# Batch loops of four engine queues unrolled, with layer-3 rows read in place and bookkeeping semaphores dropped

A Trainium2 kernel in raw Bass, reviewed for correctness before it was run.

## The reference

~~~python
import numpy as np
import jax
import jax.numpy as jnp
def _softmax(x, axis=-1):
    return jax.nn.softmax(x, axis=axis)
def _gelu(x):
    return jax.nn.gelu(x, approximate=True)
def _silu(x):
    return jax.nn.silu(x)
def _sigmoid(x):
    return jax.nn.sigmoid(x)
def _layernorm(x, axis=-1, eps=1e-05):
    m = jnp.mean(x, axis=axis, keepdims=True)
    v = jnp.var(x, axis=axis, keepdims=True)
    return (x - m) / jnp.sqrt(v + eps)
def _scatter_add(tgt, idx, src, axis=0):
    return tgt.at[idx].add(src)
def _segment_sum(src, seg, n):
    return jax.ops.segment_sum(src, seg, n)
kernel_name = 'mk_cond_resid_d4_seqx_r4_ff8993'
def setup_inputs(seed: int=0):
    np.random.seed(seed)
    _w = jnp.asarray
    def _rec_inputs():
        import jax
        import jax.numpy as jnp
        _rk = jax.random.key(seed)
        x = -0.000125 + 0.9999 * jax.random.normal(jax.random.fold_in(_rk, 1), (4, 512, 256), jnp.float32)
        _lenS = 512 - jax.random.randint(jax.random.fold_in(_rk, 7), (4,), 0, max(1, 512 // 4) + 1, jnp.int32)
        _lenS2 = 512 - jax.random.randint(jax.random.fold_in(_rk, 8), (4,), 0, max(1, 512 // 4) + 1, jnp.int32)
        cond_512 = 0.0061147 + 1.02565 * jax.random.normal(jax.random.fold_in(_rk, 11), (4, 128), jnp.float32)
        return (x, cond_512)
    x, cond_512 = _rec_inputs()
    def _L0_cond_setup():
        import jax, jax.numpy as jnp
        import numpy as np
        B, S, D, H, C = (8, 1024, 256, 64, 128)
        INIT_RANGE = 0.01
        key = jax.random.key(seed)
        ks = jax.random.split(key, 6)
        return {'hidden_states': jax.random.normal(ks[0], (B, S, D), dtype=jnp.float32), 'conditions': jax.random.normal(ks[1], (B, C), dtype=jnp.float32), 'down_project': jax.random.normal(ks[2], (D, H), dtype=jnp.float32) * INIT_RANGE, 'down_gamma': jax.random.normal(ks[3], (C, H), dtype=jnp.float32), 'down_beta': jnp.zeros((C, H), dtype=jnp.float32), 'up_project': jax.random.normal(ks[4], (H, D), dtype=jnp.float32) * INIT_RANGE, 'up_gamma': jax.random.normal(ks[5], (C, D), dtype=jnp.float32), 'up_beta': jnp.zeros((C, D), dtype=jnp.float32)}
    _L0_cond_all = _L0_cond_setup()
    _L0_cond_in = {k: v for k, v in _L0_cond_all.items() if k in ('down_project', 'down_gamma', 'down_beta', 'up_project', 'up_gamma', 'up_beta')}
    del _L0_cond_all
    def _L1_cond_setup():
        import jax, jax.numpy as jnp
        import numpy as np
        W_DIM = 128
        CLAMP = 256.0
        key = jax.random.key(seed)
        ks = jax.random.split(key, 6)
        B, L, C = (8, 2048, 256)
        return {'x': jax.random.normal(ks[0], (B, L, C), dtype=jnp.float32), 'w': jax.random.normal(ks[1], (B, W_DIM), dtype=jnp.float32), 'weight': jax.random.normal(ks[2], (C, C), dtype=jnp.float32), 'bias': jax.random.normal(ks[3], (C,), dtype=jnp.float32), 'affine_w': jax.random.normal(ks[4], (C, W_DIM), dtype=jnp.float32), 'affine_b': jnp.ones((C,), dtype=jnp.float32)}
    _L1_cond_all = _L1_cond_setup()
    _L1_cond_in = {k: v for k, v in _L1_cond_all.items() if k in ('weight', 'bias', 'affine_w', 'affine_b')}
    del _L1_cond_all
    def _L2_cond_setup():
        import jax, jax.numpy as jnp
        import numpy as np
        import math
        HEAD_NUM = 16
        EPS = 1e-08
        def modulated_linear(x, s, aff_w, aff_b, w, b):
            style = s @ aff_w.T + aff_b
            w_mod = w[None, :, :] * style[:, None, :]
            demod = jax.lax.rsqrt(jnp.sum(w_mod * w_mod, axis=2) + EPS)
            w_mod = w_mod * demod[:, :, None]
            return jnp.einsum('bni,boi->bno', x, w_mod) + b
        key = jax.random.key(seed)
        ks = jax.random.split(key, 6)
        B, N, F, S = (8, 256, 256, 128)
        return {'x': jax.random.normal(ks[0], (B, N, F), dtype=jnp.float32), 's': jax.random.normal(ks[1], (B, S), dtype=jnp.float32), 'k_aff_w': jax.random.normal(ks[2], (F, S), dtype=jnp.float32) * 0.02, 'k_aff_b': jnp.ones((F,), dtype=jnp.float32), 'k_w': jax.random.normal(ks[3], (F, F), dtype=jnp.float32) * 0.02, 'k_b': jnp.zeros((F,), dtype=jnp.float32), 'o_aff_w': jax.random.normal(ks[4], (F, S), dtype=jnp.float32) * 0.02, 'o_aff_b': jnp.ones((F,), dtype=jnp.float32), 'o_w': jax.random.normal(ks[5], (F, F), dtype=jnp.float32) * 0.02, 'o_b': jnp.zeros((F,), dtype=jnp.float32)}
    _L2_cond_all = _L2_cond_setup()
    _L2_cond_in = {k: v for k, v in _L2_cond_all.items() if k in ('k_aff_w', 'k_aff_b', 'k_w', 'k_b', 'o_aff_w', 'o_aff_b', 'o_w', 'o_b')}
    del _L2_cond_all
    def _L3_cond_setup():
        import jax, jax.numpy as jnp
        import numpy as np
        IN_DIM = 256
        OUT_DIM = 256
        MU_DIM = 128
        K = 30
        key = jax.random.key(seed)
        k1, k2, k3, k4, k5 = jax.random.split(key, 5)
        B, S = (16, 512)
        x = jax.random.normal(k1, (B, S, IN_DIM), dtype=jnp.float32)
        mu = jax.random.normal(k2, (B, MU_DIM), dtype=jnp.float32)
        W_dec = jax.random.normal(k3, (MU_DIM, (IN_DIM + 1) * K), dtype=jnp.float32) / np.sqrt(MU_DIM)
        b_dec = jax.random.normal(k4, ((IN_DIM + 1) * K,), dtype=jnp.float32) * 0.01
        V = jax.random.normal(k5, (K, OUT_DIM), dtype=jnp.float32) / np.sqrt(K)
        return {'x': x, 'mu': mu, 'W_dec': W_dec, 'b_dec': b_dec, 'V': V}
    _L3_cond_all = _L3_cond_setup()
    _L3_cond_in = {k: v for k, v in _L3_cond_all.items() if k in ('W_dec', 'b_dec', 'V')}
    del _L3_cond_all
    return {'x': x, 'cond_512': cond_512, 'L0_cond_down_project': _L0_cond_in['down_project'], 'L0_cond_down_gamma': _L0_cond_in['down_gamma'], 'L0_cond_down_beta': _L0_cond_in['down_beta'], 'L0_cond_up_project': _L0_cond_in['up_project'], 'L0_cond_up_gamma': _L0_cond_in['up_gamma'], 'L0_cond_up_beta': _L0_cond_in['up_beta'], 'L1_cond_weight': _L1_cond_in['weight'], 'L1_cond_bias': _L1_cond_in['bias'], 'L1_cond_affine_w': _L1_cond_in['affine_w'], 'L1_cond_affine_b': _L1_cond_in['affine_b'], 'L2_cond_k_aff_w': _L2_cond_in['k_aff_w'], 'L2_cond_k_aff_b': _L2_cond_in['k_aff_b'], 'L2_cond_k_w': _L2_cond_in['k_w'], 'L2_cond_k_b': _L2_cond_in['k_b'], 'L2_cond_o_aff_w': _L2_cond_in['o_aff_w'], 'L2_cond_o_aff_b': _L2_cond_in['o_aff_b'], 'L2_cond_o_w': _L2_cond_in['o_w'], 'L2_cond_o_b': _L2_cond_in['o_b'], 'L3_cond_W_dec': _L3_cond_in['W_dec'], 'L3_cond_b_dec': _L3_cond_in['b_dec'], 'L3_cond_V': _L3_cond_in['V']}
def reference(x, cond_512, L0_cond_down_project, L0_cond_down_gamma, L0_cond_down_beta, L0_cond_up_project, L0_cond_up_gamma, L0_cond_up_beta, L1_cond_weight, L1_cond_bias, L1_cond_affine_w, L1_cond_affine_b, L2_cond_k_aff_w, L2_cond_k_aff_b, L2_cond_k_w, L2_cond_k_b, L2_cond_o_aff_w, L2_cond_o_aff_b, L2_cond_o_w, L2_cond_o_b, L3_cond_W_dec, L3_cond_b_dec, L3_cond_V):
    import jax
    import jax.numpy as jnp
    def _L0_cond_ref(hidden_states, conditions, down_project, down_gamma, down_beta, up_project, up_gamma, up_beta):
        import jax, jax.numpy as jnp
        import numpy as np
        B, S, D, H, C = (8, 1024, 256, 64, 128)
        INIT_RANGE = 0.01
        dg = conditions @ down_gamma
        db = conditions @ down_beta
        ug = conditions @ up_gamma
        ub = conditions @ up_beta
        w_down = down_project[None, :, :] * dg[:, None, :] + db[:, None, :]
        down = jnp.einsum('bsd,bdh->bsh', hidden_states, w_down)
        act = jax.nn.relu(down)
        w_up = up_project[None, :, :] * ug[:, None, :] + ub[:, None, :]
        up = jnp.einsum('bsh,bhd->bsd', act, w_up)
        return up + hidden_states
    def _L1_cond_ref(x, w, weight, bias, affine_w, affine_b):
        import jax, jax.numpy as jnp
        import numpy as np
        W_DIM = 128
        CLAMP = 256.0
        B, L, C = x.shape
        gain = 1.0 / np.sqrt(W_DIM).astype(np.float32)
        styles = w @ (affine_w * gain).T + affine_b
        ws = weight[None, :, :] * styles[:, None, :]
        dcoefs = jax.lax.rsqrt(jnp.sum(ws * ws, axis=2) + 1e-08)
        xm = x * styles[:, None, :]
        y = jnp.einsum('blc,oc->blo', xm, weight)
        y = y * dcoefs[:, None, :]
        y = jnp.clip(y + bias, -CLAMP, CLAMP)
        return y
    def _L2_cond_ref(x, s, k_aff_w, k_aff_b, k_w, k_b, o_aff_w, o_aff_b, o_w, o_b):
        import jax, jax.numpy as jnp
        import numpy as np
        import math
        HEAD_NUM = 16
        EPS = 1e-08
        def modulated_linear(x, s, aff_w, aff_b, w, b):
            style = s @ aff_w.T + aff_b
            w_mod = w[None, :, :] * style[:, None, :]
            demod = jax.lax.rsqrt(jnp.sum(w_mod * w_mod, axis=2) + EPS)
            w_mod = w_mod * demod[:, :, None]
            return jnp.einsum('bni,boi->bno', x, w_mod) + b
        B, N, F = x.shape
        H = HEAD_NUM
        D = F // H
        kx = modulated_linear(x, s, k_aff_w, k_aff_b, k_w, k_b)
        kx = kx.reshape(B, N, H, D)
        q = k = v = kx
        scores = jnp.einsum('bnhd,bnjd->bnhj', q, k) / math.sqrt(D)
        A = jax.nn.softmax(scores, axis=-1)
        out = jnp.einsum('bnhj,bnjd->bnhd', A, v).reshape(B, N, F)
        out = modulated_linear(out, s, o_aff_w, o_aff_b, o_w, o_b)
        return out
    def _L3_cond_ref(x, mu, W_dec, b_dec, V):
        import jax, jax.numpy as jnp
        import numpy as np
        IN_DIM = 256
        OUT_DIM = 256
        MU_DIM = 128
        K = 30
        B = mu.shape[0]
        U = (mu @ W_dec + b_dec).reshape(B, IN_DIM + 1, K)
        param = jnp.einsum('bik,kj->bij', U, V)
        weight = param[:, :-1, :]
        bias = param[:, -1, :]
        out = jnp.einsum('bsd,bde->bse', x, weight)
        out = out + bias[:, None, :]
        return out
    x = x + _L0_cond_ref(x, cond_512, L0_cond_down_project, L0_cond_down_gamma, L0_cond_down_beta, L0_cond_up_project, L0_cond_up_gamma, L0_cond_up_beta)
    x = x + _L1_cond_ref(x, cond_512, L1_cond_weight, L1_cond_bias, L1_cond_affine_w, L1_cond_affine_b)
    x = x + _L2_cond_ref(x, cond_512, L2_cond_k_aff_w, L2_cond_k_aff_b, L2_cond_k_w, L2_cond_k_b, L2_cond_o_aff_w, L2_cond_o_aff_b, L2_cond_o_w, L2_cond_o_b)
    x = x + _L3_cond_ref(x, cond_512, L3_cond_W_dec, L3_cond_b_dec, L3_cond_V)
    return x
_drawn_inputs = setup_inputs
def setup_inputs(seed=0):
    import zlib
    import numpy as np
    out = dict(_drawn_inputs(seed))
    spreads = {'L0_cond_down_beta': (0.0, 0.1),
     'L0_cond_up_beta': (0.0, 0.1),
     'L1_cond_affine_b': (1.0, 0.2),
     'L2_cond_k_aff_b': (1.0, 0.2),
     'L2_cond_k_b': (0.0, 2.0),
     'L2_cond_o_aff_b': (1.0, 0.2),
     'L2_cond_o_b': (0.0, 2.0)}
    factors = {'L1_cond_bias': 29.354, 'L3_cond_b_dec': 6.616}
    for name, (base, spread) in spreads.items():
        noise = np.random.default_rng([zlib.crc32(name.encode()), seed]).standard_normal(out[name].shape)
        drawn = base * np.exp(spread * noise) if base else spread * noise
        out[name] = jnp.asarray(drawn.astype(out[name].dtype))
    for name, factor in factors.items():
        out[name] = (out[name] * factor).astype(out[name].dtype)
    return out
~~~

## The kernel before

This version passed the check below.

~~~python
import numpy as np
import concourse.bass as bass
from concourse import mybir
B, S, D, C = 4, 512, 256, 128
HID = 64
NH, HD = 16, 16
RANK = 30
P = 128
NC_ = D // P
TILES = 2
TOK = S // TILES
U = 2
STRIP = 32
G = P // STRIP
PL = STRIP // 2
MOD = 3
CHUNK = 2 * D
NCH = RANK // 2
GAIN = float(1.0 / np.sqrt(C).astype(np.float32))
EPS = 1e-8
CLAMP = 256.0
PAR = {}
_at = 0
for _n, _w in (("cond", B), ("affb", MOD * NC_), ("outb", 2 * NC_), ("aff", MOD * D),
               ("down", NC_ * HID), ("gbdown", 2 * HID), ("gbup", 2 * D), ("up", D)):
    PAR[_n] = slice(_at, _at + _w)
    _at += _w
PARW = _at
CONSTW = 3 * P + U
def cond_resid_kernel(nc, xT, params, weights, kb, wdec, wdecb, bdec, vmat, consts, outT):
    f32 = mybir.dt.float32
    ALU = mybir.AluOpType
    ACT = mybir.ActivationFunctionType
    AX = mybir.AxisListType
    from contextlib import ExitStack
    ctx = ExitStack()
    with ctx:
        def sb(name, shape):
            return ctx.enter_context(nc.sbuf_tensor(name, shape, f32))
        def sem(name):
            return ctx.enter_context(nc.semaphore(name))
        par = sb("par", [P, PARW])
        w_raw = sb("w_raw", [P, MOD, NC_, D])
        w_sq = sb("w_sq", [P, MOD, NC_, D])
        kb_b = sb("kb_b", [P, NH, HD])
        wdec_sb = sb("wdec_sb", [P, RANK, D])
        wdecb_sb = sb("wdecb_sb", [P, RANK])
        bdec_sb = sb("bdec_sb", [RANK, D + 1])
        v_sb = sb("v_sb", [RANK, D])
        con = sb("con", [P, CONSTW])
        x_sb = sb("x_sb", [P, B, NC_, S])
        cond_b = sb("cond_b", [P, B, P])
        cond_z = sb("cond_z", [P, STRIP])
        style = sb("style", [P, MOD, NC_, B])
        style_sq = sb("style_sq", [P, MOD, NC_, B])
        ksq_b = sb("ksq_b", [P, NC_, B, P])
        var = sb("var", [P, B * D + 2 * NC_ * B])
        root = sb("root", [P, B * D + 2 * NC_ * B])
        dem = sb("dem", [P, B * D + 2 * NC_ * B])
        dem_k = dem[:, 0:B * D].rearrange("p (b o) -> p b o", b=B)
        dem_1o = dem[:, B * D:].rearrange("p (l c b) -> p l c b", l=2, c=NC_)
        gb_down = sb("gb_down", [P, B, 2, HID])
        gb_up = sb("gb_up", [HID, B, 2, D])
        urow = sb("urow", [P, 4, 2, D])
        u_sb = sb("u_sb", [RANK, B, D])
        ub_sb = sb("ub_sb", [RANK, B])
        u_cur = sb("u_cur", [RANK, D])
        bias3 = sb("bias3", [P, NC_, B])
        w_down = sb("w_down", [P, NC_, HID])
        w_up = sb("w_up", [HID, D])
        w_l1 = sb("w_l1", [P, NC_, D])
        w_k = sb("w_k", [P, NC_, D])
        w_o = sb("w_o", [P, NC_, D])
        w_3 = sb("w_3", [P, NC_, D])
        hid = sb("hid", [HID, S])
        x0 = sb("x0", [P, NC_, S])
        y1 = sb("y1", [P, NC_, S])
        x1 = sb("x1", [P, NC_, S])
        x1b = sb("x1b", [P, NC_, S])
        x2 = sb("x2", [P, NC_, S])
        att = sb("att", [P, NC_, S])
        res = sb("res", [P, NC_, S])
        kx = [sb(f"kx{t}", [P, U, NH, HD]) for t in range(TILES)]
        kT = [sb(f"kT{t}", [P, NH, STRIP]) for t in range(TILES)]
        kTz = [sb(f"kTz{t}", [P, U, NH, STRIP]) for t in range(TILES)]
        vT = [sb(f"vT{t}", [P, HD, STRIP]) for t in range(TILES)]
        sc = sb("sc", [P, U * NH, STRIP])
        mx = sb("mx", [P, U * NH])
        sh = sb("sh", [P, U * NH, NH])
        ex = sb("ex", [P, U * NH, NH])
        zs = sb("zs", [P, U * NH])
        rz = sb("rz", [P, U * NH])
        pn = sb("pn", [P, U * NH, NH])
        pT = sb("pT", [P, NH, STRIP])
        pTz = [sb(f"pTz{t}", [P, U, NH, STRIP]) for t in range(TILES)]
        ot = [sb(f"ot{t}", [P, U, STRIP, NH]) for t in range(TILES)]
        urow_d = nc.dram_tensor("urow_d", [B, 4, G, 2, D], f32, kind="Internal").ap()
        ps_s = ctx.enter_context(nc.psum_tensor("ps_s", [P, 2, U * NH, PL], f32))
        ps_o = ctx.enter_context(nc.psum_tensor("ps_o", [P, 2, U * HD, PL], f32))
        ps_p = ctx.enter_context(nc.psum_tensor("ps_p", [P, 2, S], f32))
        ps_q = ctx.enter_context(nc.psum_tensor("ps_q", [P, 2, S], f32))
        ident = con[:, P:2 * P]
        half = [con[:, 3 * P + u:3 * P + u + 1] for u in range(U)]
        cond = par[:, PAR["cond"]]
        affb = par[:, PAR["affb"]]
        outb = par[:, PAR["outb"]]
        aff = par[:, PAR["aff"]].rearrange("p (l i) -> p l i", l=MOD)
        wd_raw = par[:, PAR["down"]].rearrange("p (c h) -> p c h", c=NC_)
        gbd_raw = par[:, PAR["gbdown"]]
        gbu_raw = par[:, PAR["gbup"]]
        wu_raw = par[0:HID, PAR["up"]]
        S_par_in = sem("par_in")
        S_w_in = sem("w_in")
        S_kb_in = sem("kb_in")
        S_con_in = sem("con_in")
        S_dec_in = sem("dec_in")
        S_x_in = sem("x_in")
        S_out_dma = sem("out_dma")
        S_ur_out = sem("ur_out")
        S_ur_in = sem("ur_in")
        S_ones_in = sem("ones_in")
        S_zeroed = sem("zeroed")
        S_conds = sem("conds")
        S_style_ps = sem("style_ps")
        S_styled = sem("styled")
        S_squares = sem("squares")
        S_style_sqs = sem("style_sqs")
        S_var_ps = sem("var_ps")
        S_vars = sem("vars")
        S_roots = sem("roots")
        S_dems = sem("dems")
        S_newton = sem("newton")
        S_gbd_ps = sem("gbd_ps")
        S_gbd = sem("gbd")
        S_gbu_ps = sem("gbu_ps")
        S_gbu = sem("gbu")
        S_urow_ps = sem("urow_ps")
        S_urow_sb = sem("urow_sb")
        S_u_added = sem("u_added")
        S_ub_added = sem("ub_added")
        S_ub_ps = sem("ub_ps")
        S_b3_ps = sem("b3_ps")
        S_b3 = sem("b3")
        S_wdown_rdy = sem("wdown_rdy")
        S_wup_rdy = sem("wup_rdy")
        S_wl1_rdy = sem("wl1_rdy")
        S_wk_rdy = sem("wk_rdy")
        S_wo_rdy = sem("wo_rdy")
        S_w3_ps = sem("w3_ps")
        S_w3_rdy = sem("w3_rdy")
        S_wdown_scaled = sem("wdown_scaled")
        S_wup_scaled = sem("wup_scaled")
        S_wk_scaled = sem("wk_scaled")
        S_tile_go = sem("tile_go")
        S_u_cur = sem("u_cur")
        S_down_ps = sem("down_ps")
        S_hid_rdy = sem("hid_rdy")
        S_up_ps = sem("up_ps")
        S_x0_rdy = sem("x0_rdy")
        S_l1_ps = sem("l1_ps")
        S_y_rdy = sem("y_rdy")
        S_clipped = sem("clipped")
        S_x1_rdy = sem("x1_rdy")
        S_x1b_rdy = sem("x1b_rdy")
        S_k_ps = sem("k_ps")
        S_kx_rdy = sem("kx_rdy")
        S_kT_rdy = sem("kT_rdy")
        S_kTz_rdy = sem("kTz_rdy")
        S_vT_rdy = sem("vT_rdy")
        S_s_ps = sem("s_ps")
        S_sc_rdy = sem("sc_rdy")
        S_mx_rdy = sem("mx_rdy")
        S_sh_rdy = sem("sh_rdy")
        S_ex_rdy = sem("ex_rdy")
        S_zs_rdy = sem("zs_rdy")
        S_rz_rdy = sem("rz_rdy")
        S_pn_rdy = sem("pn_rdy")
        S_pT_rdy = sem("pT_rdy")
        S_pTz_rdy = sem("pTz_rdy")
        S_o_ps = sem("o_ps")
        S_ot_rdy = sem("ot_rdy")
        S_tr_ps = sem("tr_ps")
        S_att_rdy = sem("att_rdy")
        S_op_ps = sem("op_ps")
        S_x2_rdy = sem("x2_rdy")
        S_l3_ps = sem("l3_ps")
        S_res_rdy = sem("res_rdy")
        block = ctx.enter_context(nc.Block())
        @block.sync
        def _(sp):
            sp.dma_start(par[:], params).then_inc(S_par_in, 16)
            sp.dma_start(x_sb[:, 0], xT[:, 0]).then_inc(S_x_in, 16)
            sp.dma_start(wdec_sb[:], wdec).then_inc(S_dec_in, 16)
            sp.dma_start(wdecb_sb[:], wdecb).then_inc(S_dec_in, 16)
            sp.dma_start(bdec_sb[:], bdec).then_inc(S_dec_in, 16)
            sp.dma_start(v_sb[:], vmat).then_inc(S_dec_in, 16)
            for b in range(1, B):
                sp.wait_ge(S_x_in, 16 * b)
                sp.dma_start(x_sb[:, b], xT[:, b]).then_inc(S_x_in, 16)
            sp.wait_ge(S_urow_sb, 4)
            for g in range(G):
                slots = 4 if 3 * G + g < NCH else 3
                sp.dma_start(urow_d[:, 0:slots, g], urow[STRIP * g:STRIP * g + B, 0:slots]).then_inc(S_ur_out, 16)
            sp.wait_ge(S_ur_out, 16 * G)
            sp.dma_start(u_sb[:], urow_d.rearrange("b n g k i -> (n g k) b i")[0:RANK]).then_inc(S_ur_in, 16)
            with sp.Fori(0, B) as b:
                sp.wait_ge(S_res_rdy, 2 * b + 2)
                sp.dma_start(outT[:, b], res[:]).then_inc(S_out_dma, 16)
            sp.wait_ge(S_out_dma, 16 * B)
        @block.gpsimd
        def _(pool):
            def weights_down_up(b):
                pool.wait_ge(S_gbd, 1)
                pool.wait_ge(S_down_ps, b)
                gd = gb_down[:, b, 0:1].to_broadcast([P, NC_, HID])
                bd = gb_down[:, b, 1:2].to_broadcast([P, NC_, HID])
                pool.tensor_tensor(w_down[:], wd_raw, gd, ALU.mult).then_inc(S_wdown_scaled, 1)
                pool.wait_ge(S_wdown_scaled, b + 1)
                pool.tensor_tensor(w_down[:], w_down[:], bd, ALU.add).then_inc(S_wdown_rdy, 1)
                pool.wait_ge(S_gbu, b + 1)
                pool.wait_ge(S_up_ps, 2 * b)
                pool.tensor_tensor(w_up[:], wu_raw, gb_up[:, b, 0], ALU.mult).then_inc(S_wup_scaled, 1)
                pool.wait_ge(S_wup_scaled, b + 1)
                pool.tensor_tensor(w_up[:], w_up[:], gb_up[:, b, 1], ALU.add).then_inc(S_wup_rdy, 1)
            def weights_l1_k(b):
                pool.wait_ge(S_styled, 6)
                pool.wait_ge(S_l1_ps, 2 * b)
                for c in range(NC_):
                    pool.tensor_scalar(w_l1[:, c], w_raw[:, 0, c], style[:, 0, c, bass.ds(b, 1)], 1.0,
                                       ALU.mult, ALU.mult).then_inc(S_wl1_rdy, 1)
                pool.wait_ge(S_k_ps, 2 * b)
                pool.wait_ge(S_newton, 1)
                for c in range(NC_):
                    pool.tensor_scalar(w_k[:, c], w_raw[:, 1, c], style[:, 1, c, bass.ds(b, 1)], 1.0,
                                       ALU.mult, ALU.mult).then_inc(S_wk_scaled, 1)
                for c in range(NC_):
                    pool.wait_ge(S_wk_scaled, 2 * b + c + 1)
                    pool.tensor_tensor(w_k[:, c], w_k[:, c], dem_k[:, b], ALU.mult).then_inc(S_wk_rdy, 1)
            def weights_o(b):
                pool.wait_ge(S_op_ps, 2 * b)
                for c in range(NC_):
                    pool.tensor_scalar(w_o[:, c], w_raw[:, 2, c], style[:, 2, c, bass.ds(b, 1)], 1.0,
                                       ALU.mult, ALU.mult).then_inc(S_wo_rdy, 1)
            def hyper_rows(b):
                pool.wait_ge(S_w3_ps, b)
                pool.tensor_copy(u_cur[:], u_sb[:, b]).then_inc(S_u_cur, 1)
            def residual_bias(b):
                pool.wait_ge(S_x1_rdy, 2 * b + 2)
                pool.wait_ge(S_x2_rdy, 2 * b)
                for c in range(NC_):
                    pool.tensor_scalar(x1b[:, c], x1[:, c], outb[:, NC_ + c:NC_ + c + 1], 0.0,
                                       ALU.add, ALU.add).then_inc(S_x1b_rdy, 1)
            pool.wait_ge(S_par_in, 16)
            pool.wait_ge(S_w_in, 16)
            weights_down_up(0)
            weights_l1_k(0)
            pool.wait_ge(S_dec_in, 64)
            residual_bias(0)
            pool.wait_ge(S_ur_in, 16)
            pool.tensor_tensor(u_sb[:], u_sb[:], bdec_sb[:, 0:D].rearrange("k (o i) -> k o i", o=1).to_broadcast([RANK, B, D]),
                               ALU.add).then_inc(S_u_added, 1)
            pool.wait_ge(S_u_added, 1)
            def batch(b, nxt):
                hyper_rows(b)
                if nxt:
                    weights_down_up(b + 1)
                    weights_l1_k(b + 1)
                weights_o(b)
                if nxt:
                    residual_bias(b + 1)
            for b in range(B):
                batch(b, b + 1 < B)
        @block.scalar
        def _(act):
            act.dma_start(con[:], consts).then_inc(S_con_in, 16)
            act.dma_start(w_raw[:], weights).then_inc(S_w_in, 16)
            act.dma_start(kb_b[:], kb.to_broadcast([P, D]).rearrange("p (h d) -> p h d", h=NH)).then_inc(S_kb_in, 16)
            act.wait_ge(S_w_in, 16)
            nc.scalar.activation(w_sq[:], w_raw[:], ACT.Square).then_inc(S_squares, 1)
            for b in range(B):
                act.wait_ge(S_gbu_ps, b + 1)
                nc.scalar.activation(gb_up[:, b], ps_q[0:HID, b % 2].rearrange("h (g i) -> h g i", g=2), ACT.Copy).then_inc(S_gbu, 1)
            act.wait_ge(S_vars, 2)
            nc.scalar.activation(root[:], var[:], ACT.Sqrt).then_inc(S_roots, 1)
            def relu(b):
                act.wait_ge(S_down_ps, b + 1)
                act.wait_ge(S_up_ps, 2 * b)
                nc.scalar.activation(hid[:], ps_q[0:HID, 0], ACT.Relu).then_inc(S_hid_rdy, 1)
            def demodulate(b):
                for c in range(NC_):
                    act.wait_ge(S_l1_ps, 2 * b + c + 1)
                    act.wait_ge(S_x1_rdy, 2 * b)
                    nc.scalar.activation(y1[:, c], ps_q[:, c], ACT.Identity, bias=outb[:, c:c + 1],
                                         scale=dem_1o[:, 0, c, bass.ds(b, 1)]).then_inc(S_y_rdy, 1)
            def exponentials(b, t):
                act.wait_ge(S_sh_rdy, 2 * b + t + 1)
                act.wait_ge(S_pn_rdy, 2 * b + t)
                nc.scalar.activation(ex[:], sh[:], ACT.Exp, scale=HD ** -0.5).then_inc(S_ex_rdy, 1)
            def attention_copy(b):
                act.wait_ge(S_op_ps, 2 * b)
                for c in range(NC_):
                    act.wait_ge(S_tr_ps, 2 * b + c + 1)
                    nc.scalar.activation(att[:, c], ps_q[:, c], ACT.Copy).then_inc(S_att_rdy, 1)
            def result(b):
                act.wait_ge(S_b3, 1)
                act.wait_ge(S_out_dma, 16 * b)
                for c in range(NC_):
                    act.wait_ge(S_l3_ps, 2 * b + c + 1)
                    nc.scalar.activation(res[:, c], ps_q[:, c], ACT.Identity,
                                         bias=bias3[:, c, bass.ds(b, 1)]).then_inc(S_res_rdy, 1)
            relu(0)
            demodulate(0)
            for n in range(4):
                act.wait_ge(S_urow_ps, n + 1)
                src = (ps_s, ps_s, ps_o, ps_o)[n][:, n % 2].rearrange("p m l -> p (m l)")
                nc.scalar.activation(urow[:, n].rearrange("p k i -> p (k i)"), src, ACT.Copy).then_inc(S_urow_sb, 1)
            def batch(b, nxt):
                if nxt:
                    relu(b + 1)
                exponentials(b, 0)
                if nxt:
                    demodulate(b + 1)
                exponentials(b, 1)
                attention_copy(b)
                result(b)
            with act.Fori(0, B - 1) as b:
                batch(b, True)
            batch(B - 1, False)
        @block.vector
        def _(dve):
            v = nc.vector
            v.memset(ps_s[:], 0.0)
            v.memset(ps_o[:], 0.0).then_inc(S_zeroed, 1)
            v.memset(cond_z[:], 0.0).then_inc(S_zeroed, 1)
            dve.wait_ge(S_par_in, 16)
            dve.wait_ge(S_zeroed, 2)
            v.tensor_copy(cond_b[:], cond.rearrange("p (b o) -> p b o", o=1).to_broadcast([P, B, P])).then_inc(S_conds, 1)
            v.tensor_copy(cond_z[:, 0:B], cond).then_inc(S_conds, 1)
            dve.wait_ge(S_style_ps, 1)
            for l in range(MOD):
                for c in range(NC_):
                    n = l * NC_ + c
                    v.tensor_scalar(style[:, l, c], ps_p[:, 0, B * n:B * n + B], GAIN if l == 0 else 1.0,
                                    affb[:, n:n + 1], ALU.mult, ALU.add).then_inc(S_styled, 1)
            dve.wait_ge(S_styled, 6)
            v.tensor_tensor(style_sq[:], style[:], style[:], ALU.mult).then_inc(S_style_sqs, 1)
            dve.wait_ge(S_style_sqs, 1)
            v.tensor_copy(ksq_b[:], style_sq[:, 1].rearrange("p c (b o) -> p c b o", o=1).to_broadcast([P, NC_, B, P])).then_inc(S_style_sqs, 1)
            dve.wait_ge(S_gbd_ps, 1)
            v.tensor_copy(gb_down[:], ps_p[:, 1].rearrange("p (b g h) -> p b g h", b=B, g=2)).then_inc(S_gbd, 1)
            dve.wait_ge(S_var_ps, 1)
            v.tensor_scalar(var[:, 0:B * D], ps_o[:].rearrange("p b m l -> p (b m l)"), EPS, None, ALU.add).then_inc(S_vars, 1)
            v.tensor_scalar(var[:, B * D:], ps_p[:, 0, 64:64 + 2 * NC_ * B], EPS, None, ALU.add).then_inc(S_vars, 1)
            dve.wait_ge(S_roots, 1)
            v.reciprocal(dem[:], root[:]).then_inc(S_dems, 1)
            dve.wait_ge(S_dems, 1)
            v.tensor_tensor(root[:], dem[:], dem[:], ALU.mult).then_inc(S_dems, 1)
            dve.wait_ge(S_dems, 2)
            v.tensor_tensor(root[:], root[:], var[:], ALU.mult).then_inc(S_dems, 1)
            dve.wait_ge(S_dems, 3)
            v.tensor_scalar(root[:], root[:], -0.5, 1.5, ALU.mult, ALU.add).then_inc(S_dems, 1)
            dve.wait_ge(S_dems, 4)
            v.tensor_tensor(dem[:], dem[:], root[:], ALU.mult).then_inc(S_newton, 1)
            def layer0_residual(b):
                dve.wait_ge(S_x_in, 16 * b + 16)
                dve.wait_ge(S_l1_ps, 2 * b)
                for c in range(NC_):
                    dve.wait_ge(S_up_ps, 2 * b + c + 1)
                    v.scalar_tensor_tensor(x0[:, c], x_sb[:, b, c], 2.0, ps_p[:, c], ALU.mult, ALU.add).then_inc(S_x0_rdy, 1)
            def layer1_residual(b):
                dve.wait_ge(S_k_ps, 2 * b)
                dve.wait_ge(S_x1b_rdy, 2 * b)
                for c in range(NC_):
                    dve.wait_ge(S_y_rdy, 2 * b + c + 1)
                    v.tensor_scalar(y1[:, c], y1[:, c], -CLAMP, CLAMP, ALU.max, ALU.min).then_inc(S_clipped, 1)
                for c in range(NC_):
                    dve.wait_ge(S_clipped, 2 * b + c + 1)
                    v.tensor_tensor(x1[:, c], x0[:, c], y1[:, c], ALU.add).then_inc(S_x1_rdy, 1)
            def keys(b, t):
                n = 2 * b + t
                dve.wait_ge(S_k_ps, n + 1)
                dve.wait_ge(S_kb_in, 16)
                v.tensor_tensor(kx[t][:], ps_p[:, t].rearrange("p (u h d) -> p u h d", u=U, h=NH),
                                kb_b[:].rearrange("p (o h) d -> p o h d", o=1).to_broadcast([P, U, NH, HD]), ALU.add).then_inc(S_kx_rdy, 1)
                dve.wait_ge(S_kx_rdy, n + 1)
                dve.wait_ge(S_s_ps, 2 * b)
                v.transpose(kT[t][:], kx[t][:].rearrange("p u h d -> p h u d")).then_inc(S_kT_rdy, 1)
                dve.wait_ge(S_kT_rdy, n + 1)
                for u in range(U):
                    v.tensor_scalar(kTz[t][:, u], kT[t][:], half[u], None, ALU.mult).then_inc(S_kTz_rdy, 1)
            def values(b, t):
                n = 2 * b + t
                dve.wait_ge(S_o_ps, 2 * b)
                v.transpose(vT[t][:], kx[t][:].rearrange("p u j d -> p d u j")).then_inc(S_vT_rdy, 1)
            def softmax_shift(b, t):
                n = 2 * b + t
                dve.wait_ge(S_s_ps, n + 1)
                v.transpose(sc[:], ps_s[:].rearrange("p b m l -> p m b l")).then_inc(S_sc_rdy, 1)
                dve.wait_ge(S_sc_rdy, n + 1)
                v.reduce_max(mx[:], sc[:, :, 0:NH], AX.X).then_inc(S_mx_rdy, 1)
                dve.wait_ge(S_mx_rdy, n + 1)
                v.tensor_tensor(sh[:], sc[:, :, 0:NH],
                                mx[:].rearrange("p (m o) -> p m o", o=1).to_broadcast([P, U * NH, NH]),
                                ALU.subtract).then_inc(S_sh_rdy, 1)
            def softmax_norm(b, t):
                n = 2 * b + t
                dve.wait_ge(S_ex_rdy, n + 1)
                v.reduce_sum(zs[:], ex[:], AX.X).then_inc(S_zs_rdy, 1)
                dve.wait_ge(S_zs_rdy, n + 1)
                v.reciprocal(rz[:], zs[:]).then_inc(S_rz_rdy, 1)
                dve.wait_ge(S_rz_rdy, n + 1)
                v.tensor_tensor(pn[:], ex[:], rz[:].rearrange("p (m o) -> p m o", o=1).to_broadcast([P, U * NH, NH]),
                                ALU.mult).then_inc(S_pn_rdy, 1)
                dve.wait_ge(S_pn_rdy, n + 1)
                v.transpose(pT[:], pn[:].rearrange("p (u h) j -> p h u j", u=U)).then_inc(S_pT_rdy, 1)
                dve.wait_ge(S_pT_rdy, n + 1)
                dve.wait_ge(S_o_ps, 2 * b)
                for u in range(U):
                    v.tensor_scalar(pTz[t][:, u], pT[:], half[u], None, ALU.mult).then_inc(S_pTz_rdy, 1)
            def attention_out(b, t):
                n = 2 * b + t
                dve.wait_ge(S_o_ps, n + 1)
                dve.wait_ge(S_tr_ps, 2 * b)
                v.transpose(ot[t][:].rearrange("p u d h -> p u h d"),
                            ps_o[:].rearrange("p b m l -> p m b l")).then_inc(S_ot_rdy, 1)
            def layer3_weight(b):
                dve.wait_ge(S_l3_ps, 2 * b)
                dve.wait_ge(S_w3_ps, b + 1)
                for c in range(NC_):
                    eye = con[:, P * (1 - c):P * (1 - c) + D]
                    v.tensor_tensor(w_3[:, c], ps_q[:, 1, D * c:D * c + D], eye, ALU.add).then_inc(S_w3_rdy, 1)
            def layer2_residual(b):
                dve.wait_ge(S_x1b_rdy, 2 * b + 2)
                dve.wait_ge(S_l3_ps, 2 * b)
                for c in range(NC_):
                    dve.wait_ge(S_op_ps, 2 * b + c + 1)
                    v.scalar_tensor_tensor(x2[:, c], ps_p[:, c], dem_1o[:, 1, c, bass.ds(b, 1)], x1b[:, c],
                                           ALU.mult, ALU.add).then_inc(S_x2_rdy, 1)
            dve.wait_ge(S_con_in, 16)
            layer0_residual(0)
            layer1_residual(0)
            keys(0, 0)
            keys(0, 1)
            dve.wait_ge(S_ub_ps, 1)
            v.tensor_scalar(ub_sb[:], ps_q[0:RANK, 0, 0:B], bdec_sb[:, D:D + 1], None, ALU.add).then_inc(S_ub_added, 1)
            dve.wait_ge(S_b3_ps, 1)
            v.tensor_copy(bias3[:], ps_q[:, 0, 64:64 + NC_ * B].rearrange("p (c b) -> p c b", c=NC_)).then_inc(S_b3, 1)
            def batch(b, nxt):
                values(b, 0)
                values(b, 1)
                softmax_shift(b, 0)
                layer3_weight(b)
                softmax_norm(b, 0)
                if nxt:
                    layer0_residual(b + 1)
                softmax_shift(b, 1)
                softmax_norm(b, 1)
                if nxt:
                    layer1_residual(b + 1)
                attention_out(b, 0)
                if nxt:
                    keys(b + 1, 0)
                attention_out(b, 1)
                if nxt:
                    keys(b + 1, 1)
                layer2_residual(b)
            with dve.Fori(0, B - 1) as b:
                batch(b, True)
            batch(B - 1, False)
        @block.tensor
        def _(pe):
            mm = nc.tensor.matmul
            pe.wait_ge(S_par_in, 16)
            for l in range(MOD):
                for c in range(NC_):
                    n = l * NC_ + c
                    last = mm(ps_p[:, 0, B * n:B * n + B], aff[:, l, P * c:P * c + P], cond, start=True, stop=True)
            last.then_inc(S_style_ps, 1)
            pe.wait_ge(S_conds, 1)
            for b in range(B):
                last = mm(ps_p[:, 1, P * b:P * b + P], cond_b[:, b], gbd_raw, start=True, stop=True)
            last.then_inc(S_gbd_ps, 1)
            for b in range(B):
                if b >= 2:
                    pe.wait_ge(S_gbu, b - 1)
                mm(ps_q[0:HID, b % 2], cond_b[:, b, 0:HID], gbu_raw, start=True, stop=True).then_inc(S_gbu_ps, 1)
            pe.wait_ge(S_squares, 1)
            pe.wait_ge(S_style_sqs, 2)
            pe.wait_ge(S_zeroed, 1)
            for b in range(B):
                for c in range(NC_):
                    mm(ps_o[:].rearrange("p b m l -> p (b m l)")[:, D * b:D * b + D], ksq_b[:, c, b], w_sq[:, 1, c],
                       start=c == 0, stop=c == NC_ - 1)
            for i, l in enumerate((0, 2)):
                for h in range(NC_):
                    for c in range(NC_):
                        at = 64 + B * (NC_ * i + h)
                        last = mm(ps_p[:, 0, at:at + B], w_sq[:, l, c, P * h:P * h + P], style_sq[:, l, c],
                                  start=c == 0, stop=c == NC_ - 1)
            last.then_inc(S_var_ps, 1)
            def down(b, first=False):
                pe.wait_ge(S_x_in, 16 * b + 16)
                pe.wait_ge(S_wdown_rdy, b + 1)
                if first:
                    pe.wait_ge(S_gbu, B)
                else:
                    pe.wait_ge(S_res_rdy, 2 * (b - 1))
                for c in range(NC_):
                    last = mm(ps_q[0:HID, 0], w_down[:, c], x_sb[:, b, c], start=c == 0, stop=c == NC_ - 1)
                last.then_inc(S_down_ps, 1)
            def layer3_weight(b):
                pe.wait_ge(S_u_cur, b + 1)
                pe.wait_ge(S_res_rdy, 2 * b)
                for c in range(NC_):
                    last = mm(ps_q[:, 1, D * c:D * c + D], u_cur[:, P * c:P * c + P], v_sb[:], start=True, stop=True)
                last.then_inc(S_w3_ps, 1)
            def up(b, first=False):
                pe.wait_ge(S_hid_rdy, b + 1)
                pe.wait_ge(S_wup_rdy, b + 1)
                if first:
                    pe.wait_ge(S_vars, 2)
                else:
                    pe.wait_ge(S_x2_rdy, 2 * (b - 1))
                for c in range(NC_):
                    mm(ps_p[:, c], w_up[:, P * c:P * c + P], hid[:], start=True, stop=True).then_inc(S_up_ps, 1)
            def layer1(b):
                pe.wait_ge(S_wl1_rdy, 2 * b + 2)
                pe.wait_ge(S_x0_rdy, 2 * b + 2)
                pe.wait_ge(S_w3_rdy, 2 * b)
                for h in range(NC_):
                    for c in range(NC_):
                        last = mm(ps_q[:, h], w_l1[:, c, P * h:P * h + P], x0[:, c], start=c == 0, stop=c == NC_ - 1)
                    last.then_inc(S_l1_ps, 1)
            def keys(b, t):
                pe.wait_ge(S_wk_rdy, 2 * b + 2)
                pe.wait_ge(S_x1_rdy, 2 * b + 2)
                for u in range(U):
                    for c in range(NC_):
                        at = TOK * t + P * u
                        last = mm(ps_p[:, t, D * u:D * u + D], x1[:, c, at:at + P], w_k[:, c],
                                  start=c == 0, stop=c == NC_ - 1)
                last.then_inc(S_k_ps, 1)
            def scores(b, t):
                n = 2 * b + t
                pe.wait_ge(S_kTz_rdy, 2 * n + 2)
                pe.wait_ge(S_sc_rdy, n)
                pe.sem_inc(S_tile_go, 1)
                for p in range(STRIP):
                    for g in range(G):
                        r = slice(STRIP * g, STRIP * g + STRIP)
                        last = mm(ps_s[STRIP * g:STRIP * g + NH, p // PL, :, p % PL], kT[t][r, :, p],
                                  kTz[t][r, :, :, p], start=True, stop=True)
                last.then_inc(S_s_ps, 1)
            def attend(b, t):
                n = 2 * b + t
                pe.wait_ge(S_pTz_rdy, 2 * n + 2)
                pe.wait_ge(S_vT_rdy, n + 1)
                pe.wait_ge(S_ot_rdy, n)
                pe.sem_inc(S_tile_go, 1)
                for p in range(STRIP):
                    for g in range(G):
                        r = slice(STRIP * g, STRIP * g + STRIP)
                        last = mm(ps_o[STRIP * g:STRIP * g + HD, p // PL, :, p % PL], vT[t][r, :, p],
                                  pTz[t][r, :, :, p], start=True, stop=True)
                last.then_inc(S_o_ps, 1)
            def transposes(b, nxt):
                pe.wait_ge(S_ot_rdy, 2 * b + 2)
                if nxt:
                    pe.wait_ge(S_y_rdy, 2 * b + 4)
                else:
                    pe.wait_ge(S_w3_rdy, 2 * b + 2)
                for h in range(NC_):
                    for t in range(TILES):
                        for u in range(U):
                            at = TOK * t + P * u
                            d = HD // NC_ * h
                            last = nc.tensor.transpose(ps_q[:, h, at:at + P], ot[t][:, u, d:d + HD // NC_].rearrange("p d h -> p (d h)"), ident)
                    last.then_inc(S_tr_ps, 1)
            def layer2_out(b, nxt):
                pe.wait_ge(S_wo_rdy, 2 * b + 2)
                pe.wait_ge(S_att_rdy, 2 * b + 2)
                if nxt:
                    pe.wait_ge(S_kx_rdy, 2 * b + 4)
                for h in range(NC_):
                    for c in range(NC_):
                        last = mm(ps_p[:, h], w_o[:, c, P * h:P * h + P], att[:, c], start=c == 0, stop=c == NC_ - 1)
                    last.then_inc(S_op_ps, 1)
            def layer3(b):
                pe.wait_ge(S_w3_rdy, 2 * b + 2)
                pe.wait_ge(S_x2_rdy, 2 * b + 2)
                for h in range(NC_):
                    for c in range(NC_):
                        last = mm(ps_q[:, h], w_3[:, c, P * h:P * h + P], x2[:, c], start=c == 0, stop=c == NC_ - 1)
                    last.then_inc(S_l3_ps, 1)
            down(0, first=True)
            up(0, first=True)
            layer1(0)
            keys(0, 0)
            keys(0, 1)
            pe.wait_ge(S_dec_in, 64)
            pe.wait_ge(S_conds, 2)
            pe.wait_ge(S_vars, 1)
            for n in range(4):
                for g in range(G):
                    j = G * n + g
                    bank = (ps_s, ps_s, ps_o, ps_o)[n][STRIP * g:STRIP * g + STRIP, n % 2].rearrange("p m l -> p (m l)")
                    if j < NCH:
                        last = mm(bank, cond_z[:], wdec_sb[:, 2 * j:2 * j + 2], start=True, stop=True)
                last.then_inc(S_urow_ps, 1)
            pe.wait_ge(S_y_rdy, 2)
            mm(ps_q[0:RANK, 0, 0:B], wdecb_sb[:], cond, start=True, stop=True).then_inc(S_ub_ps, 1)
            pe.wait_ge(S_ub_added, 1)
            for h in range(NC_):
                last = mm(ps_q[:, 0, 64 + B * h:64 + B * h + B], v_sb[:, P * h:P * h + P], ub_sb[:], start=True, stop=True)
            last.then_inc(S_b3_ps, 1)
            pe.wait_ge(S_urow_sb, 4)
            pe.wait_ge(S_b3, 1)
            def batch(b, nxt):
                scores(b, 0)
                if nxt:
                    down(b + 1)
                layer3_weight(b)
                if nxt:
                    up(b + 1)
                scores(b, 1)
                if nxt:
                    layer1(b + 1)
                attend(b, 0)
                if nxt:
                    keys(b + 1, 0)
                attend(b, 1)
                if nxt:
                    keys(b + 1, 1)
                transposes(b, nxt)
                layer2_out(b, nxt)
                layer3(b)
            with pe.Fori(0, B - 1) as b:
                batch(b, True)
            batch(B - 1, False)
def kernel(x, cond_512, L0_cond_down_project, L0_cond_down_gamma, L0_cond_down_beta,
           L0_cond_up_project, L0_cond_up_gamma, L0_cond_up_beta, L1_cond_weight, L1_cond_bias,
           L1_cond_affine_w, L1_cond_affine_b, L2_cond_k_aff_w, L2_cond_k_aff_b, L2_cond_k_w,
           L2_cond_k_b, L2_cond_o_aff_w, L2_cond_o_aff_b, L2_cond_o_w, L2_cond_o_b, L3_cond_W_dec,
           L3_cond_b_dec, L3_cond_V):
    import concourse.bacc as bacc
    from concourse.bass_utils import run_bass_kernel_spmd
    def halves(a):
        a = np.asarray(a).reshape(NC_, P, -1)
        return a.transpose(1, 0, 2).reshape(P, -1)
    def by_dim(a):
        a = np.asarray(a)
        return a.reshape((NH, HD) + a.shape[1:]).swapaxes(0, 1).reshape(a.shape)
    up = np.zeros((P, D), np.float32)
    up[:HID] = np.asarray(L0_cond_up_project)
    params = np.concatenate(
        [np.asarray(cond_512).T]
        + [halves(a) for a in (L1_cond_affine_b, L2_cond_k_aff_b, by_dim(L2_cond_o_aff_b), L1_cond_bias, L2_cond_o_b)]
        + [np.asarray(a).T for a in (L1_cond_affine_w, L2_cond_k_aff_w, by_dim(L2_cond_o_aff_w))]
        + [halves(L0_cond_down_project)]
        + [np.asarray(a) for a in (L0_cond_down_gamma, L0_cond_down_beta, L0_cond_up_gamma, L0_cond_up_beta)]
        + [up], axis=1)
    weights = np.stack([halves(np.asarray(a).T) for a in (L1_cond_weight, L2_cond_k_w)]
                       + [halves(by_dim(np.asarray(L2_cond_o_w).T))], axis=1)
    wdec = np.asarray(L3_cond_W_dec).reshape(C, D + 1, RANK).transpose(0, 2, 1)
    eye = np.zeros((P, CONSTW), np.float32)
    eye[:, P:2 * P] = np.eye(P)
    for u in range(U):
        eye[:, 3 * P + u] = np.arange(P) % STRIP // (STRIP // U) == u
    arrays = {
        "xT": np.asarray(x).reshape(B, S, NC_, P).transpose(3, 0, 2, 1),
        "params": params,
        "weights": weights.reshape(P, MOD, NC_, D),
        "kb": np.asarray(L2_cond_k_b).reshape(1, D),
        "wdec": wdec[:, :, :D],
        "wdecb": wdec[:, :, D],
        "bdec": np.asarray(L3_cond_b_dec).reshape(D + 1, RANK).T,
        "vmat": np.asarray(L3_cond_V),
        "consts": eye,
    }
    arrays = {k: np.ascontiguousarray(a) for k, a in arrays.items()}
    nc = bacc.Bacc("TRN2", target_bir_lowering=False, num_devices=1)
    args = [nc.dram_tensor(k, a.shape, mybir.dt.from_np(a.dtype), kind="ExternalInput").ap() for k, a in arrays.items()]
    out = nc.dram_tensor("outT", (P, B, NC_, S), mybir.dt.float32, kind="ExternalOutput").ap()
    cond_resid_kernel(nc, *args, out)
    r = run_bass_kernel_spmd(nc, [arrays], core_ids=[0])
    got = r.results[0]["outT"]
    return np.ascontiguousarray(got.transpose(1, 3, 2, 0).reshape(B, S, D))
~~~

## The change

The hardware loops on the sync, scalar, vector and tensor queues become Python loops over the four batches, so every batch index is a constant and the `bass.ds(b, 1)` slices become plain slices. With constant indices the tensor engine can take its layer-3 stationary operand straight from `u_sb[:, b]`. The per-batch copy into `u_cur`, its semaphore and its handshake with GpSimd therefore go away. The `S_tile_go` increments, which nothing waits on, are removed as well.

~~~diff
--- before.py
+++ after.py
@@ -63,9 +63,8 @@
         gb_up = sb("gb_up", [HID, B, 2, D])
         urow = sb("urow", [P, 4, 2, D])
         u_sb = sb("u_sb", [RANK, B, D])
         ub_sb = sb("ub_sb", [RANK, B])
-        u_cur = sb("u_cur", [RANK, D])
         bias3 = sb("bias3", [P, NC_, B])
         w_down = sb("w_down", [P, NC_, HID])
         w_up = sb("w_up", [HID, D])
         w_l1 = sb("w_l1", [P, NC_, D])
@@ -150,10 +149,8 @@
         S_w3_rdy = sem("w3_rdy")
         S_wdown_scaled = sem("wdown_scaled")
         S_wup_scaled = sem("wup_scaled")
         S_wk_scaled = sem("wk_scaled")
-        S_tile_go = sem("tile_go")
-        S_u_cur = sem("u_cur")
         S_down_ps = sem("down_ps")
         S_hid_rdy = sem("hid_rdy")
         S_up_ps = sem("up_ps")
         S_x0_rdy = sem("x0_rdy")
@@ -202,9 +199,9 @@
                 slots = 4 if 3 * G + g < NCH else 3
                 sp.dma_start(urow_d[:, 0:slots, g], urow[STRIP * g:STRIP * g + B, 0:slots]).then_inc(S_ur_out, 16)
             sp.wait_ge(S_ur_out, 16 * G)
             sp.dma_start(u_sb[:], urow_d.rearrange("b n g k i -> (n g k) b i")[0:RANK]).then_inc(S_ur_in, 16)
-            with sp.Fori(0, B) as b:
+            for b in range(B):
                 sp.wait_ge(S_res_rdy, 2 * b + 2)
                 sp.dma_start(outT[:, b], res[:]).then_inc(S_out_dma, 16)
             sp.wait_ge(S_out_dma, 16 * B)
         @block.gpsimd
@@ -225,26 +222,23 @@
             def weights_l1_k(b):
                 pool.wait_ge(S_styled, 6)
                 pool.wait_ge(S_l1_ps, 2 * b)
                 for c in range(NC_):
-                    pool.tensor_scalar(w_l1[:, c], w_raw[:, 0, c], style[:, 0, c, bass.ds(b, 1)], 1.0,
+                    pool.tensor_scalar(w_l1[:, c], w_raw[:, 0, c], style[:, 0, c, b:b + 1], 1.0,
                                        ALU.mult, ALU.mult).then_inc(S_wl1_rdy, 1)
                 pool.wait_ge(S_k_ps, 2 * b)
                 pool.wait_ge(S_newton, 1)
                 for c in range(NC_):
-                    pool.tensor_scalar(w_k[:, c], w_raw[:, 1, c], style[:, 1, c, bass.ds(b, 1)], 1.0,
+                    pool.tensor_scalar(w_k[:, c], w_raw[:, 1, c], style[:, 1, c, b:b + 1], 1.0,
                                        ALU.mult, ALU.mult).then_inc(S_wk_scaled, 1)
                 for c in range(NC_):
                     pool.wait_ge(S_wk_scaled, 2 * b + c + 1)
                     pool.tensor_tensor(w_k[:, c], w_k[:, c], dem_k[:, b], ALU.mult).then_inc(S_wk_rdy, 1)
             def weights_o(b):
                 pool.wait_ge(S_op_ps, 2 * b)
                 for c in range(NC_):
-                    pool.tensor_scalar(w_o[:, c], w_raw[:, 2, c], style[:, 2, c, bass.ds(b, 1)], 1.0,
+                    pool.tensor_scalar(w_o[:, c], w_raw[:, 2, c], style[:, 2, c, b:b + 1], 1.0,
                                        ALU.mult, ALU.mult).then_inc(S_wo_rdy, 1)
-            def hyper_rows(b):
-                pool.wait_ge(S_w3_ps, b)
-                pool.tensor_copy(u_cur[:], u_sb[:, b]).then_inc(S_u_cur, 1)
             def residual_bias(b):
                 pool.wait_ge(S_x1_rdy, 2 * b + 2)
                 pool.wait_ge(S_x2_rdy, 2 * b)
                 for c in range(NC_):
@@ -258,11 +252,9 @@
             residual_bias(0)
             pool.wait_ge(S_ur_in, 16)
             pool.tensor_tensor(u_sb[:], u_sb[:], bdec_sb[:, 0:D].rearrange("k (o i) -> k o i", o=1).to_broadcast([RANK, B, D]),
                                ALU.add).then_inc(S_u_added, 1)
-            pool.wait_ge(S_u_added, 1)
             def batch(b, nxt):
-                hyper_rows(b)
                 if nxt:
                     weights_down_up(b + 1)
                     weights_l1_k(b + 1)
                 weights_o(b)
@@ -290,9 +282,9 @@
                 for c in range(NC_):
                     act.wait_ge(S_l1_ps, 2 * b + c + 1)
                     act.wait_ge(S_x1_rdy, 2 * b)
                     nc.scalar.activation(y1[:, c], ps_q[:, c], ACT.Identity, bias=outb[:, c:c + 1],
-                                         scale=dem_1o[:, 0, c, bass.ds(b, 1)]).then_inc(S_y_rdy, 1)
+                                         scale=dem_1o[:, 0, c, b:b + 1]).then_inc(S_y_rdy, 1)
             def exponentials(b, t):
                 act.wait_ge(S_sh_rdy, 2 * b + t + 1)
                 act.wait_ge(S_pn_rdy, 2 * b + t)
                 nc.scalar.activation(ex[:], sh[:], ACT.Exp, scale=HD ** -0.5).then_inc(S_ex_rdy, 1)
@@ -306,9 +298,9 @@
                 act.wait_ge(S_out_dma, 16 * b)
                 for c in range(NC_):
                     act.wait_ge(S_l3_ps, 2 * b + c + 1)
                     nc.scalar.activation(res[:, c], ps_q[:, c], ACT.Identity,
-                                         bias=bias3[:, c, bass.ds(b, 1)]).then_inc(S_res_rdy, 1)
+                                         bias=bias3[:, c, b:b + 1]).then_inc(S_res_rdy, 1)
             relu(0)
             demodulate(0)
             for n in range(4):
                 act.wait_ge(S_urow_ps, n + 1)
@@ -322,11 +314,10 @@
                     demodulate(b + 1)
                 exponentials(b, 1)
                 attention_copy(b)
                 result(b)
-            with act.Fori(0, B - 1) as b:
-                batch(b, True)
-            batch(B - 1, False)
+            for b in range(B):
+                batch(b, b + 1 < B)
         @block.vector
         def _(dve):
             v = nc.vector
             v.memset(ps_s[:], 0.0)
@@ -433,9 +424,9 @@
                 dve.wait_ge(S_x1b_rdy, 2 * b + 2)
                 dve.wait_ge(S_l3_ps, 2 * b)
                 for c in range(NC_):
                     dve.wait_ge(S_op_ps, 2 * b + c + 1)
-                    v.scalar_tensor_tensor(x2[:, c], ps_p[:, c], dem_1o[:, 1, c, bass.ds(b, 1)], x1b[:, c],
+                    v.scalar_tensor_tensor(x2[:, c], ps_p[:, c], dem_1o[:, 1, c, b:b + 1], x1b[:, c],
                                            ALU.mult, ALU.add).then_inc(S_x2_rdy, 1)
             dve.wait_ge(S_con_in, 16)
             layer0_residual(0)
             layer1_residual(0)
@@ -463,11 +454,10 @@
                 attention_out(b, 1)
                 if nxt:
                     keys(b + 1, 1)
                 layer2_residual(b)
-            with dve.Fori(0, B - 1) as b:
-                batch(b, True)
-            batch(B - 1, False)
+            for b in range(B):
+                batch(b, b + 1 < B)
         @block.tensor
         def _(pe):
             mm = nc.tensor.matmul
             pe.wait_ge(S_par_in, 16)
@@ -508,12 +498,12 @@
                 for c in range(NC_):
                     last = mm(ps_q[0:HID, 0], w_down[:, c], x_sb[:, b, c], start=c == 0, stop=c == NC_ - 1)
                 last.then_inc(S_down_ps, 1)
             def layer3_weight(b):
-                pe.wait_ge(S_u_cur, b + 1)
+                pe.wait_ge(S_u_added, 1)
                 pe.wait_ge(S_res_rdy, 2 * b)
                 for c in range(NC_):
-                    last = mm(ps_q[:, 1, D * c:D * c + D], u_cur[:, P * c:P * c + P], v_sb[:], start=True, stop=True)
+                    last = mm(ps_q[:, 1, D * c:D * c + D], u_sb[:, b, P * c:P * c + P], v_sb[:], start=True, stop=True)
                 last.then_inc(S_w3_ps, 1)
             def up(b, first=False):
                 pe.wait_ge(S_hid_rdy, b + 1)
                 pe.wait_ge(S_wup_rdy, b + 1)
@@ -543,9 +533,8 @@
             def scores(b, t):
                 n = 2 * b + t
                 pe.wait_ge(S_kTz_rdy, 2 * n + 2)
                 pe.wait_ge(S_sc_rdy, n)
-                pe.sem_inc(S_tile_go, 1)
                 for p in range(STRIP):
                     for g in range(G):
                         r = slice(STRIP * g, STRIP * g + STRIP)
                         last = mm(ps_s[STRIP * g:STRIP * g + NH, p // PL, :, p % PL], kT[t][r, :, p],
@@ -555,9 +544,8 @@
                 n = 2 * b + t
                 pe.wait_ge(S_pTz_rdy, 2 * n + 2)
                 pe.wait_ge(S_vT_rdy, n + 1)
                 pe.wait_ge(S_ot_rdy, n)
-                pe.sem_inc(S_tile_go, 1)
                 for p in range(STRIP):
                     for g in range(G):
                         r = slice(STRIP * g, STRIP * g + STRIP)
                         last = mm(ps_o[STRIP * g:STRIP * g + HD, p // PL, :, p % PL], vT[t][r, :, p],
@@ -633,11 +621,10 @@
                     keys(b + 1, 1)
                 transposes(b, nxt)
                 layer2_out(b, nxt)
                 layer3(b)
-            with pe.Fori(0, B - 1) as b:
-                batch(b, True)
-            batch(B - 1, False)
+            for b in range(B):
+                batch(b, b + 1 < B)
 def kernel(x, cond_512, L0_cond_down_project, L0_cond_down_gamma, L0_cond_down_beta,
            L0_cond_up_project, L0_cond_up_gamma, L0_cond_up_beta, L1_cond_weight, L1_cond_bias,
            L1_cond_affine_w, L1_cond_affine_b, L2_cond_k_aff_w, L2_cond_k_aff_b, L2_cond_k_w,
            L2_cond_k_b, L2_cond_o_aff_w, L2_cond_o_aff_b, L2_cond_o_w, L2_cond_o_b, L3_cond_W_dec,
~~~

## The check

The check is the build for the chip, then a run in the instruction-level simulator with its race detector on. The run must end, and the outputs must be finite and agree with the reference within bounds. The ways it can end:

A. it passes
B. a data race: two accesses to the same memory (SBUF, PSUM or DRAM) that nothing orders, a PSUM bank conflict among them
C. a semaphore race: a wait that different increments can meet, or an increment or clear that is not ordered with a wait and can change what the wait sees
D. deadlock or hang: instructions wait on each other for ever, whether the build finds the cycle, the simulator stops, or the run times out
E. NaN or inf turns up in an output or on the way
F. wrong values: finite, but they differ from the reference by more than the check allows
G. a read of memory that was never written or still holds another tile's data, or an access out of bounds
H. the build refuses the kernel: no space, an operand or instruction that the hardware rules do not allow, or a check of the builder such as low-precision accumulation
I. the chip stops the program with an error

## The review, before the run

**`u_sb`, formerly staged through `u_cur`.** The DMA writes `u_sb`, and GpSimd waits `pool.wait_ge(S_ur_in, 16)` before adding `bdec_sb` in place with `.then_inc(S_u_added, 1)`. PE now waits `pe.wait_ge(S_u_added, 1)` in every `layer3_weight(b)`. There is one increment and a threshold of 1, and nothing writes `u_sb` afterwards, so one wait serves all four batches. The operand is `u_sb[:, b, P*c:P*c+P]`, shape [30, 128] from partition 0, the same shape and values as `u_cur`. The dropped `pool.wait_ge(S_u_added, 1)` protected only the copy; no later Pool instruction reads `u_sb`.

**Order lost with `S_w3_ps` on Pool and `S_u_cur` on PE.** These could have covered other hazards transitively, so each Pool buffer was checked for its own wait at trip b+1:
- `w_down`: `S_down_ps` ≥ b+1.
- `w_up`: `S_up_ps` ≥ 2b+2.
- `w_l1`: `S_l1_ps` ≥ 2b+2.
- `w_k`: `S_k_ps` ≥ 2b+2, with `S_wk_scaled` between its two passes.
- `w_o` of batch b: `S_op_ps` ≥ 2b.
- `x1b`: `S_x2_rdy` ≥ 2b+2, and `S_x1_rdy` ≥ 2b+4 for its source.

Each PE reader waits on the matching `*_rdy`. DVE overwrites `x1` only after `S_x1b_rdy` and `S_k_ps`. Nothing leaned on the removed handshake.

**PSUM.** `layer3_weight(b)` writes `ps_q` bank 1 after `S_res_rdy` ≥ 2b. `layer1(b+1)` reuses both banks after `S_w3_rdy` ≥ 2b+2, and `up(b+1)` has already waited for the relu of bank 0. `transposes` waits `S_y_rdy` ≥ 2b+4, or `S_w3_rdy` on the last trip. At b=0, `S_urow_sb` 4 and `S_b3` 1 clear the prologue's readers. These are the same waits as before.

**Removed `sem_inc(S_tile_go, 1)`.** This place deserves the least trust. `scores` and `attend` are the only loops over four row groups, and the increment stood between their waits and the first matmul. If a wait were folded into the g=0 matmul, weights for row groups 1–3 might be fetched early. The Trainium skill's page on TensorE says weight loads for a non-conflicting row group can be pulled ahead of in-flight matmuls, while matmuls start and finish in program order.

The code still issues `pe.wait_ge(S_kTz_rdy, 2 * n + 2)` and `pe.wait_ge(S_sc_rdy, n)` as queue instructions ahead of all 128 matmuls. `attend` likewise waits on `S_pTz_rdy`, `S_vT_rdy` and `S_ot_rdy`. On most trips the operand waits precede a final PSUM-reuse wait, which in-order matmuls respect. Quadrant g always pairs with row tile g, so no two row tiles share a bank and quadrant. Nobody waits on `S_tile_go`, so its absence cannot stall anything. A data-race report here is the main residual risk.

**Counts.** Eight tiles give `S_kTz_rdy` and `S_pTz_rdy` 16 increments; the last waits ask for 2·7+2 = 16. `S_res_rdy` reaches 8 and SP's last wait is 8. `S_out_dma` reaches 64, with one store in flight because `result(b)` waits for 16·b. `S_w3_ps` reaches 4 and DVE's last wait is 4. The smallest threshold is 0, a value already used in the prologue, as in `relu(0)`; none is negative.

**Deadlock.** Per-queue order matches the looped version, and `nxt` is false only at b=3. The new wait on `S_u_added` needs `S_ur_in`, then `S_urow_sb`, then PE's urow matmuls, all before PE's first batch. Pool's `residual_bias(0)` needs only `S_x1_rdy` 2. There is no cycle.

**Shapes and build.** `b:b+1` gives [P, 1] scalars as `bass.ds(b, 1)` did. Batch 3 already ran with a constant index on ACT, DVE and PE. SBUF use falls by `u_cur`, and two semaphores fewer are used.

**Numerics and initialisation.** The removed copy was fp32 to fp32, so values are identical. The PSUM memsets and prologue writes are untouched.

Chances: A 74, B 12, C 3, D 3, E 1, F 2, G 1, H 3, I 1.

Forecast: A

## The result

The version passed the check.

## Which parts matter

Each of these was run through the same check:

- the change without its part at lines 67 to 155 (from `u_cur = sb("u_cur", [RANK, D])`) of the kernel before: passed the check

## Why

The version passed, and the waits printed in it account for the points below, except what the dropped `sem_inc` was there for.

**`u_sb` read in place.** Two writers touch `u_sb`. The DMA load increments `S_ur_in`. Then GpSimd's in-place add of `bdec_sb` runs after `pool.wait_ge(S_ur_in, 16)` and ends in `.then_inc(S_u_added, 1)`. Nothing writes `u_sb` after that. PE reads it in `layer3_weight(b)` after `pe.wait_ge(S_u_added, 1)`, so one increment and a constant threshold of 1 serve all four batches.

The small slip here would be to keep the old threshold `b + 1` on the new semaphore. `layer3_weight(1)` would then wait for 2, while the add is issued once and raises the count only to 1, so PE would stop there for good (not run). Waiting on `S_ur_in` instead would let the matmul read rows while the add rewrites them (not run).

**The handshake that disappeared.** `pool.wait_ge(S_w3_ps, b)` used to hold Pool back once per batch from batch 1 on. Pool's remaining writes carry waits of their own:
- `w_down`: `pool.wait_ge(S_down_ps, b)`
- `w_up`: `pool.wait_ge(S_up_ps, 2 * b)`
- `w_l1`: `pool.wait_ge(S_l1_ps, 2 * b)`
- `w_k`: `pool.wait_ge(S_k_ps, 2 * b)`
- `w_o`: `pool.wait_ge(S_op_ps, 2 * b)`
- `x1b`: `pool.wait_ge(S_x2_rdy, 2 * b)`

If one of these had been missing and the `u_cur` handshake had covered it, removing the handshake would have opened an overwrite of a buffer still in use. `S_w3_ps` itself stays in use, because DVE waits `dve.wait_ge(S_w3_ps, b + 1)`.

**Unrolling.** Apart from the removed handshake and increments, the four `batch(b, b + 1 < B)` calls issue the same sequence as the old loop plus its last call. `nxt` is true for b = 0, 1, 2 and false for b = 3. With `nxt` true on the last trip, the code would index `x_sb[:, 4]` in a buffer of four batches (not run). The totals close: `S_res_rdy` gets 2 per batch, 8 in all, and SP's last wait is 2·3 + 2 = 8. `S_out_dma` gets 64 against `16 * B`.

**PSUM and the dropped `sem_inc(S_tile_go, 1)`.** No queue waits on `S_tile_go`, so no count depends on it. Both row-tiled loops still put their operand and reuse waits before the first matmul. For `scores` these are `pe.wait_ge(S_kTz_rdy, 2 * n + 2)` and `pe.wait_ge(S_sc_rdy, n)`. Operand rows and output partitions both start at `STRIP * g`. In these two loops row tile g therefore always writes quadrant g, and two row tiles never meet in one bank and quadrant.

**What the runs decide.** The single left-out run keeps the declarations of `u_cur`, `S_tile_go` and `S_u_cur` and applies the rest; it also passed. So the pass does not depend on the space or the semaphores those declarations free. No run restores the `sem_inc` calls alone or the `u_cur` copy alone. Why the `sem_inc` stood there, and whether the builder attaches the preceding waits to the first matmul, is not settled.

## On a chip

The Trainium skill's page on TensorE says a weight load for a non-conflicting row group can be pulled ahead of matmuls in flight. In `scores` and `attend` the four row groups follow their waits with no `sem_inc` between, and whether a chip could then load `kT` or `vT` too early is not shown by the simulator pass. No chip run is shown.

## The review in hindsight

The forecast of A was right. Two steps decided it: tracing `u_sb` to a single final increment ("There is one increment and a threshold of 1, and nothing writes `u_sb` afterwards"), and finding, for each Pool buffer, a wait of its own that remains after the handshake was removed. Both stand in the printed code, and the run agrees.

One step is weaker than it reads. On the removed `sem_inc` the review says "On most trips the operand waits precede a final PSUM-reuse wait, which in-order matmuls respect". It does not say which trips are the exception. At b = 0, t = 0 in `scores`, n is 0, so `pe.wait_ge(S_sc_rdy, n)` has threshold 0 and `S_kTz_rdy` is the last wait with a threshold above 0; in `attend`, `S_ot_rdy` is likewise 0. The review also left open how the builder attaches waits. It named this as the least trusted place and put the residual chance on a data race, which is a fair account of what could not be read off the code.

## What to carry to other kernels

When a staging copy and its handshake are removed, find the last write to the original buffer and make the reader wait on that write's own increment, with a threshold that matches how often the increment happens. If the buffer is written again later, that write must be ordered after the read. Then list every other buffer used by each engine that lost a wait and check that each still has a guard of its own. When a hardware loop becomes a Python loop, check the last trip's flag and compare total increments with the largest wait.
